# A change to a kernel

A Trainium2 kernel in raw Bass. Each change is traced through the code before it is run; then its result is given, and at the end why.

## The inputs

From the reference program:

~~~python
kernel_name = 'mk_metaformer_d2_conv_nhwc1024_r4_0cff22'
~~~

The reference program's inputs, by name, type and shape:

~~~text
x: float32 [4, 24, 16, 256]
L0_conv_W_qkv: float32 [256, 768]
L0_conv_W_proj: float32 [256, 256]
L0_conv_b_proj: float32 [256]
L0_ffn_gate_w: float32 [256, 8]
L0_ffn_gate_b: float32 [8]
L0_ffn_w1: float32 [8, 256, 1024]
L0_ffn_b1: float32 [8, 1024]
L0_ffn_w2: float32 [8, 1024, 256]
L0_ffn_b2: float32 [8, 256]
L1_conv_W_qkv: float32 [256, 768]
L1_conv_W_proj: float32 [256, 256]
L1_conv_b_proj: float32 [256]
L1_ffn_router_w: float32 [256, 8]
L1_ffn_W1: float32 [8, 256, 1344]
L1_ffn_b1: float32 [8, 1344]
L1_ffn_W2: float32 [8, 672, 256]
L1_ffn_b2: float32 [8, 256]
~~~

## The kernel

This version passes the check below. Parts that the changes do not touch are left out, as marked.

~~~python
from contextlib import ExitStack
import concourse.bass as bass
from concourse import mybir
F32 = mybir.dt.float32
F32R = mybir.dt.float32r
BF16 = mybir.dt.bfloat16
I32 = mybir.dt.int32
ALU = mybir.AluOpType
ACT = mybir.ActivationFunctionType
AX = mybir.AxisListType
P = 128
B, N, PIX, C = 4, 24, 16, 256
BN = B * N
TOKENS = B * N * PIX
TILES = TOKENS // P
KC = C // P
HEADS, HD = 16, 16
HPH = P // HD
GROUP = 4
HGROUPS = HEADS // GROUP
NPT = P // PIX
E, TOPK = 8, 2
# ... lines 23 to 26 left out
TABLE = MAX_BLOCKS + 3
TAB = MAX_BLOCKS + MAX_BLOCKS % 2
ROW_CHUNKS = 4
BUSY_LOAD, BUSY_TOP, BUSY_LIST, BUSY_GATHER, BUSY_LAYER, BUSY_LAST = 32, 28, 16, 12, 18, 4
XT_BANKS = (0, 1, 2, 3, 4, 6)
SLOTS = 3
V_BANKS = (7, 4, 6)
FOLD_MM, FOLD = 3, 7
PIECES = 4
# ... lines 36 to 46 stand in the diff
LN_EPS = (1e-6, 1e-5)
class LayerSems:
    def __init__(self, sem, L):
# ... lines 50 to 100 left out
        self.silu = sem(f"silu_{L}")
        self.h = sem(f"h_{L}")
        self.hT_mm = sem(f"hT_mm_{L}")
# ... lines 104 to 110 stand in the diff
        self.e_sb = sem(f"e_sb_{L}")
        self.added = sem(f"added_{L}")
        self.y_moved = sem(f"y_moved_{L}")
        self.raw_ready = sem(f"raw_ready_{L}")
        self.first_hi = sem(f"first_hi_{L}")
        self.pool_split = sem(f"pool_split_{L}")
        self.w_hi = sem(f"w_hi_{L}")
        self.w_lo = sem(f"w_lo_{L}")
        self.moe_done = sem(f"moe_done_{L}")
def metaformer(nc, x, conv_w, ffn_w, out):
    with ExitStack() as ctx:
        def sb(name, shape, dt=F32):
            return ctx.enter_context(nc.sbuf_tensor(name, shape, dt))
# ... lines 124 to 126 left out
        bank = [banks[:, i, :] for i in range(8)]
        w_hi = sb("w_hi", [P, SLOTS, SLOT_WORDS], F32R)
        w_lo = sb("w_lo", [P, SLOTS, SLOT_WORDS], F32R)
        raw = sb("raw", [P, 2, SLOT_WORDS])
# ... lines 131 to 138 left out
        hT_hi = sb("hT_hi", [P, 8, P], F32R)
        hT_lo = sb("hT_lo", [P, 8, P], F32R)
        xT_hi = sb("xT_hi", [P, KC, P], F32R)
        xT_lo = sb("xT_lo", [P, KC, P], F32R)
        h_sb = sb("h_sb", [P, 1024])
# ... lines 144 to 147 left out
        expert_io = sb("expert_io", [P, KC * TOKENS - PAIRS * P // 2])
        onehot_row = sb("onehot_row", [P, PAIRS, P], BF16)
        wqkv = sb("wqkv", [P, KC, 3 * C + E])
# ... lines 151 to 157 stand in the diff
        probs = region_a[0:BN, 0:HEADS * BN].rearrange("p (h m) -> p h m", h=HEADS)
        qmask = region_a[:, 1536:1536 + HEADS * BN].rearrange("p (h n) -> p h n", h=HEADS)
        o_sb = region_a[0:BN, :].rearrange("p (q c) -> p q c", q=PIX)
        xnT = region_b[:, :].rearrange("p (k t) -> p k t", k=KC)
        outT = region_b[:, :].rearrange("p (k n q) -> p k n q", k=KC, q=PIX)
        v_sb = raw[0:BN, 1, 0:PIX * (C + E)].rearrange("p (q c) -> p q c", q=PIX)
# ... lines 164 to 208 left out
        tab_pieces = sb("tab_pieces", [1, TABLE], I32)
# ... lines 210 to 218 left out
        silu_g = expert_io[:, 2 * C:2 * C + FFN[1].chunk * 2]
# ... lines 220 to 223 left out
        ident = sb("ident", [P, P])
# ... lines 225 to 259 left out
        part_in = [sem(f"part_in{i}") for i in range(PIECES)]
        raw_dma = [sem(f"raw_dma{i}") for i in range(2)]
# ... lines 262 to 264 left out
        def wait_xn(eng, s, tiles):
            eng.wait_ge(s.xn, min(tiles, ACT_TILES))
            if tiles > ACT_TILES:
                eng.wait_ge(s.xn_dve, tiles - ACT_TILES)
        def register(b):
            return not isinstance(b, int)
        def after(b, n):
            return register(b) or b >= n
        def y_sb(b):
            return y_rows[:, bass.ds((b % 2) * C, C)] if register(b) else y_rows[:, (b % 2) * C:(b % 2 + 1) * C]
        def col(tab, b):
            return tab[:, bass.ds(b, 1)] if register(b) else tab[:, b:b + 1]
# ... lines 277 to 290 left out
        def block_loop(eng, step, lead, tab=None, gates=None):
# ... lines 292 to 296 left out
            if tab is not None:
                eng.wait_ge(tab, 3)
            steps(eng, 2, lead, blocks, step)
            for n in range(lead, 0, -1):
                step(blocks - n, ahead=False)
            step(blocks, ahead=False, last=True)
# ... lines 303 to 311 stand in the diff
            first, end = pieces
            def piece(i):
                with eng.If(first + i < end):
                    split(first + i)
                    if i + 1 < PIECES:
                        piece(i + 1)
                with eng.Else():
                    eng.nop()
            piece(0)
# ... lines 321 to 331 stand in the diff
                v = src.rearrange("(i p) c -> p i c", p=P)
                s = lay[L]
                for done, a, b in ((s.x_in0, 0, 2), (s.x_in1, 2, 4), (s.x_in2, 4, 8), (s.x_in3, 8, 12)):
                    sp.dma_start(xres[:, a:b, :], v[:, a:b, :]).then_inc(done, 16)
            def load_conv(L):
                w_qkv, w_proj, b_proj = conv_w[L]
                sp.dma_start(wqkv[:, :, 0:3 * C], w_qkv.rearrange("(k p) n -> p k n", p=P)).then_inc(lay[L].conv_in, 16)
                sp.dma_start(wproj[:, :, 0:C], w_proj.rearrange("(k p) n -> p k n", p=P)).then_inc(lay[L].conv_in, 16)
                sp.dma_start(bproj[:, :], b_proj.partition_broadcast(P)).then_inc(lay[L].conv_in, 16)
            def load_route(L):
                router, router_b = ffn_w[L][0:2]
                sp.dma_start(wroute[:, :, :], router.rearrange("(k p) n -> p k n", p=P)).then_inc(lay[L].route_in, 16)
                sp.dma_start(b_col[:, :], conv_w[L][2].rearrange("(k p) -> p k", p=P), allow_slow_non_contiguous=True).then_inc(lay[L].route_in, 16)
                if router_b is not None:
                    sp.dma_start(broute[:, :], router_b.partition_broadcast(P)).then_inc(lay[L].route_in, 16)
            def load_seed(L, e):
# ... lines 348 to 354 stand in the diff
                sp.wait_ge(seed_dma, 16 * seeds[0])
                sp.sem_inc(seed_in, 1)
            def load_expert(L, e, half):
# ... lines 358 to 368 stand in the diff
                        sp.wait_ge(lay[L].w_lo, PIECES * (e - 2) + pieces)
                        if pieces == -(-f.wide // (WORDS[L] // PIECES)):
# ... lines 371 to 387 stand in the diff
                sp.wait_ge(raw_dma[half], 16 * loads[half])
                sp.sem_inc(lay[L].raw_ready, 1)
            loads = [0, 0]
# ... lines 391 to 394 left out
            for L in range(2):
# ... lines 396 to 402 left out
                for g in range(3):
                    sp.wait_ge(s.xn2, 4 * (g + 1))
                    sp.dma_start(xn_v[:, 4 * g:4 * g + 4, :], xn2[:, 4 * g:4 * g + 4, :]).then_inc(s.store, 16)
                    sp.dma_start(dst[:, 4 * g:4 * g + 4, :], xres[:, 4 * g:4 * g + 4, :]).then_inc(s.store, 16)
                sp.wait_ge(s.store, 6 * 16)
# ... lines 408 to 414 left out
                sp.wait_ge(s.gathered, 16)
                load_expert(L, SLOTS + 1, 1)
                expert_loaded(L, 1)
                if L == 0:
                    load_conv(1)
                    sp.wait_ge(s.lg, 1)
# ... lines 421 to 424 left out
                for e in range(E - 2, E):
                    sp.wait_ge(s.w_lo, PIECES * e + 1)
                    load_seed(L, e)
                    seed_loaded()
                if L == 0:
                    sp.wait_ge(s.w_lo, PIECES * E)
                    load_expert(1, 0, 0)
                    sp.wait_ge(s.moe_done, 1)
                    load_x(1, mid_dram)
            sp.wait_ge(lay[1].tab, 2)
            sp.wait_ge(lay[1].added, 16 * block_count(sp))
            sp.sem_inc(lay[1].moe_done, 1)
        @block.gpsimd
        def _(pool):
            cc = [0]
            def made(ins):
                cc[0] += 1
                ins.then_inc(made_seq, 1)
                pool.wait_ge(made_seq, cc[0])
# ... lines 444 to 467 left out
            made(pool.tensor_copy(iota[:, :], iota_i[:, :]))
            made(pool.tensor_scalar(expert_m8[:, :], iota[:, 0:E], float(E), None, ALU.subtract))
            made(pool.iota(token_i[:, :], pattern=[[P, TILES]], base=0, channel_multiplier=0))
            made(pool.tensor_copy(tile_first[:, :], token_i[:, :]))
            made(pool.iota(token_i[:, 0:1], pattern=[[0, 1]], base=1, channel_multiplier=1))
            made(pool.tensor_copy(token_id[:, :], token_i[:, 0:1]))
            made(pool.tensor_copy(iota_bf[:, :], iota_i[:, :]))
# ... lines 475 to 482 stand in the diff
            for L in range(2):
                s = lay[L]
                w = WORDS[L] // PIECES
# ... lines 486 to 491 stand in the diff
                pool.wait_ge(s.blk_hot, 1)
                blk_value(nc.gpsimd, 1, tile_first[:, :].unsqueeze(1).to_broadcast([P, TOPK, TILES])
# ... lines 494 to 498 left out
                def gather(b):
                    if after(b, 2):
                        pool.wait_ge(s.xT_mm, b)
                        pool.wait_ge(s.gathered, 16 * (b - 1))
                        pool.tensor_copy(gcol[:, :], col(gather_tab, b)).then_inc(s.gcol, 1)
                        pool.wait_ge(s.gcol, b - 1)
                        pool.sem_inc(rows_go, 1)
                    rows = gcol[:, :] if after(b, 2) else gather_tab[:, b:b + 1]
                    pool.indirect_dma_start(out=xg if after(b, 1) else xg_first, out_offset=None, in_=xn_dram,
                                            in_offset=bass.IndirectOffsetOnAxis(ap=rows, axis=0)
                                            ).then_inc(s.gathered if after(b, 1) else s.gathered_first, 16)
                def scatter(b):
# ... lines 511 to 514 left out
                    pool.tensor_copy(scol[:, :], col(scatter_tab, b)).then_inc(s.scol, 1)
# ... lines 516 to 529 left out
                def last_scatter(b):
                    pool.wait_ge(s.gathered, 16 * b)
                    pool.tensor_copy(gcol[:, :], col(scatter_tab, b)).then_inc(s.scol, 1)
# ... lines 533 to 552 left out
        def _(act):
            for L in range(2):
                s, f = lay[L], FFN[L]
                def deviations(g, second):
                    act.wait_ge(s.var, TILES * second + 4 * (g + 1))
                    nc.scalar.activation(std[:, 4 * g:4 * g + 4], mean_var[:, 4 * g:4 * g + 4, 1], ACT.Sqrt
                                         ).then_inc(s.std, 1)
                def first_high(p, end):
# ... lines 561 to 567 stand in the diff
                    act.wait_ge(lay[0].moe_done, 1)
                    first_high(0, PIECES)
                for g in range(3):
                    deviations(g, 0)
                    for i in range(4 * g - 4, 4 * g):
                        if 0 <= i < ACT_TILES:
                            act.wait_ge(s.rstd, g)
                            nc.scalar.activation(xn[:, i, :], xres[:, i, :], ACT.Identity,
                                                 bias=less_mean[:, i:i + 1], scale=rstd[:, i:i + 1]
# ... lines 577 to 582 left out
                def values_out(j):
                    if L == 1 and j == 0:
                        act.wait_ge(lay[0].store, 96)
                    for q in (2 * j, 2 * j + 1):
                        act.wait_ge(s.v_mm, q + 1)
                        nc.scalar.copy(v_sb[:, q, :], bank[V_BANKS[q % 3]][0:BN, 0:C + E]).then_inc(s.v, 1)
                def exponentials(g):
                    act.wait_ge(s.sub, g + 1)
                    for h in range(GROUP * g, GROUP * (g + 1)):
                        o = (h - GROUP * g) * BN
                        exps = nc.scalar.activation(probs[:, h, :], bank[g][0:BN, o:o + BN], ACT.Exp,
                                                    bias=less_max[:, h:h + 1], accum_out=row_sum[:, h:h + 1])
# ... lines 595 to 646 left out
                for g in range(3):
# ... lines 648 to 652 left out
                    for i in range(4 * g, 4 * g + 4):
                        nc.scalar.activation(xn2[:, i, :], xres[:, i, :], ACT.Identity,
                                             bias=less_mean[:, i:i + 1], scale=rstd[:, i:i + 1]).then_inc(s.xn2, 1)
                act.wait_ge(s.top2, 1)
                if L == 0:
# ... lines 658 to 664 stand in the diff
                        act.wait_ge(s.h_mm, f.chunks * b)
                    nc.scalar.copy(xT_hi[:, :, :], bank[7][:, 0:C].rearrange("p (k s) -> p k s", k=KC)
                                   ).then_inc(s.xT_hi, 1)
                def expert_of(b):
                    return act.value_load(col(tab_e, b), min_val=0, max_val=E - 1)
                def seed(b, e):
                    act.wait_ge(seed_in, e + (E * L + 1))
                    if after(b, 1):
                        act.wait_ge(s.h, 2 * b)
                    nc.scalar.copy(banks[:, 0:f.chunks, 0:f.chunk],
                                   seed_row(L, e % SLOTS)[:, 0:f.wide].rearrange("p (c n) -> p c n", c=f.chunks)
                                   ).then_inc(s.seeded, 1)
# ... lines 677 to 698 stand in the diff
                    for j in range(2):
                        if L == 0 and j == 1 and ahead:
                            e_next = expert_of(b + 1)
                            pieces = piece_range(act, b)
                        act.wait_ge(s.h_mm, f.chunks * b + j + 1)
                        if L == 0:
                            if after(b, 1):
                                act.wait_ge(s.hT_mm, 2 * b)
                            nc.scalar.activation(h_sb[:, f.chunk * j:f.chunk * (j + 1)], bank[j][:, 0:f.chunk],
                                                 ACT.Silu).then_inc(s.h, 1)
                        else:
                            if after(b, 1):
# ... lines 711 to 724 stand in the diff
                block_loop(act, step, 1, s.tab)
        @block.vector
        def _(dve):
# ... lines 728 to 730 left out
            for L in range(2):
# ... lines 732 to 740 left out
                def stats_of(tiles, eps):
# ... lines 742 to 747 left out
                    nc.vector.tensor_scalar(mean_var[:, a:b, 1], mean_var[:, a:b, 1], eps, None,
                                            ALU.add).then_inc(s.var, len(tiles))
                def reciprocals(g, second):
                    dve.wait_ge(s.std, 3 * second + g + 1)
                    tiles = slice(4 * g, 4 * g + 4)
                    chain(nc.vector.reciprocal(rstd[:, tiles], std[:, tiles]))
                    nc.vector.scalar_tensor_tensor(out=less_mean[:, tiles], in0=mean_var[:, tiles, 0], scalar=-1.0,
                                                   in1=rstd[:, tiles], op0=ALU.mult, op1=ALU.mult).then_inc(s.rstd, 1)
                def normalise(i, dst, done):
                    nc.vector.tensor_scalar(dst[:, i, :], xres[:, i, :], mean_var[:, i, 0:1], rstd[:, i:i + 1],
                                            ALU.subtract, ALU.mult).then_inc(done, 1)
# ... lines 759 to 762 left out
                def x_here(j):
                    dve.wait_ge((s.x_in0, s.x_in1, s.x_in2, s.x_in2, s.x_in3, s.x_in3)[j], 16)
                    if L == 1:
                        tiles = slice(2 * j, 2 * j + 2)
# ... lines 767 to 967 left out
                chain(nc.vector.tensor_tensor(gate[:, 1, :], small[:, 0, :], gate[:, 0, :], ALU.mult))
                for v in range(2):
                    chain(nc.vector.tensor_copy(gate_part[:, v, :, :], gate[:, :, :]))
                    chain(nc.vector.tensor_tensor(gate[:, :, :], gate[:, :, :], gate_part[:, v, :, :], ALU.subtract))
# ... lines 972 to 989 stand in the diff
                    if after(b, 1):
                        dve.wait_ge(s.e_sb, b)
                    nc.vector.tensor_scalar(gated_bias[:, :], seed_row(L, e % SLOTS)[:, f.wide:f.wide + C],
                                            col(gate_tab, b), None, ALU.mult).then_inc(s.gated, 1)
# ... lines 994 to 997 left out
                done, due, free = blk_e[:, 1, :], blk_e[:, 2, 0:TABLE - 3], blk_e[:, 3, :]
# ... lines 999 to 1014 left out
                def last_onehot(b):
                    nc.vector.scalar_tensor_tensor(out=last_rel[:, :], in0=tile_first[:, :], scalar=-1.0,
                                                   in1=col(id_sb[:, 0, :], b).to_broadcast([P, TILES]),
                                                   op0=ALU.mult, op1=ALU.add).then_inc(last_hot, 1)
                    dve.wait_ge(last_hot, 1)
                    for a, tiles in ((512, slice(0, 4)), (2048, slice(4, TILES))):
                        n = tiles.stop - tiles.start
                        nc.vector.tensor_tensor(region_b[:, a:a + n * P].rearrange("p (i t) -> p i t", i=n),
                                                iota[:, :].unsqueeze(1).to_broadcast([P, n, P]),
                                                last_rel[:, tiles].unsqueeze(2).to_broadcast([P, n, P]),
# ... lines 1025 to 1041 stand in the diff
                    if L == 1 and not last:
# ... lines 1043 to 1055 stand in the diff
                        dve.wait_ge(s.e_mm, b)
# ... lines 1057 to 1070 stand in the diff
        def _(pe):
            def product(out, hi, lo, w_high, w_low, first, last, onto=False):
                pe.matmul(out, hi, w_high, start=first, stop=False, skip_group_check=onto)
                pe.matmul(out, hi, w_low, start=False, stop=False, skip_group_check=onto)
                return pe.matmul(out, lo, w_high, start=False, stop=last, skip_group_check=onto)
# ... lines 1076 to 1083 left out
            for L in range(2):
                s, f = lay[L], FFN[L]
                pe.wait_ge(s.route_in, 48 if L == 0 else 32)
                for k in range(KC):
                    mm = pe.matmul(bank[5][:, 0:E], all_ones[:, :], wroute[:, k, :], start=(k == 0), stop=(k == KC - 1))
                mm.then_inc(fold_mm, 1)
                for j in range(6):
                    wait_xn(pe, s, 2 * j + 2)
                    for i in range(2):
                        for k in range(KC):
                            mm = pe.transpose(bank[XT_BANKS[j]][:, (2 * i + k) * P:(2 * i + k + 1) * P],
                                              xn[:, 2 * j + i, k * P:(k + 1) * P], ident[:, :])
                    mm.then_inc(s.xnT_mm, 1)
                def values(j):
                    for q in (2 * j, 2 * j + 1):
# ... lines 1099 to 1102 left out
                        for k in range(KC):
                            of_pixel = xnT[:, k, :].rearrange("p (n q) -> p q n", q=PIX)[:, q, :]
                            mm = pe.matmul(bank[V_BANKS[q % 3]][0:BN, 0:C + E], of_pixel,
                                           wqkv[:, k, 2 * C:3 * C + E], start=(k == 0), stop=(k == KC - 1))
                        mm.then_inc(s.v_mm, 1)
                def scores(g):
# ... lines 1109 to 1111 left out
                    for h in range(GROUP * g, GROUP * (g + 1)):
                        o = (h - GROUP * g) * BN
                        mm = pe.matmul(bank[g][0:BN, o:o + BN], qmask[:, h, :], kT[:, h // HPH, :],
                                       start=False, stop=(h % GROUP == GROUP - 1))
                    mm.then_inc(s.s_mm, 1)
                def attn_transpose(g):
                    pe.wait_ge(s.attn, g + 1)
                    for h in range(GROUP * g, GROUP * (g + 1)):
                        o = (h - GROUP * g) * BN
                        mm = pe.transpose(bank[g][0:BN, o:o + BN], probs[:, h, :], ident[0:BN, 0:BN])
                    mm.then_inc(s.aT_mm, 1)
# ... lines 1123 to 1165 left out
                for j in range(8):
# ... lines 1167 to 1173 left out
                    mm.then_inc(s.av_mm, 1)
                for j in range(8):
# ... lines 1176 to 1181 left out
                    for q in range(4):
                        mm = pe.transpose(bank[4 + j % 4][:, q * BN:(q + 1) * BN], o_sb[:, q0 + q, k * P:(k + 1) * P],
                                          ident[0:BN, 0:BN])
                    mm.then_inc(s.oT_mm, 1)
# ... lines 1186 to 1188 left out
                for j in range(6):
                    if j >= 4:
                        pe.wait_ge(s.attn, HGROUPS + j - 3)
                    for i in range(2):
                        n = NPT * (2 * j + i)
                        for k in range(KC):
                            mm = pe.matmul(bank[2 * (j % 4) + i][:, 0:C + E], outT[:, k, n:n + NPT, :], wproj[:, k, :],
                                           start=(k == 0), stop=(k == KC - 1))
                    mm.then_inc(s.y_mm, 1)
# ... lines 1198 to 1208 left out
                for j in range(PAIRS):
                    if j % (PAIRS // ROW_CHUNKS) == 0:
                        pe.wait_ge(s.hot_rows, j // (PAIRS // ROW_CHUNKS) + 2)
                    mm = pe.matmul(bank[5][:, 0:2 * TAB], onehot_row[:, j, :],
                                   onehot_blk[:, j, 0:2, :].rearrange("p v b -> p (v b)"),
                                   start=(j == 0), stop=(j == PAIRS - 1))
                mm.then_inc(s.tab_mm, 1)
# ... lines 1216 to 1221 left out
                def x_transpose(b):
                    rows = xg if after(b, 1) else xg_first
                    if after(b, 1):
                        pe.wait_ge(s.gathered, 16 * b)
                        pe.wait_ge(s.xT_lo, b)
                    else:
                        pe.wait_ge(s.gathered_first, 16)
# ... lines 1229 to 1235 stand in the diff
                def first_product(b, e):
                    pe.wait_ge(s.xT_lo, b + 1)
                    pe.wait_ge(s.w_lo, e * PIECES + PIECES)
                    high, _ = expert_views(w_hi, L, e % SLOTS)
                    low, _ = expert_views(w_lo, L, e % SLOTS)
                    pe.wait_ge(s.seeded, b + 1)
                    for c in order:
                        cs = slice(c * f.chunk, (c + 1) * f.chunk)
                        for k in range(KC):
                            mm = product(bank[c][:, 0:f.chunk], xT_hi[:, k, :], xT_lo[:, k, :], high[:, k, cs],
                                         low[:, k, cs], False, k == KC - 1, onto=True)
                        mm.then_inc(s.h_mm, 1)
                def h_transpose(b):
                    for j in range(2):
# ... lines 1250 to 1271 stand in the diff
                        e_old = expert_of(b - 1)
                    e_new = expert_of(b + 1)
                    x_transpose(b + 1)
                    if after(b, 1):
# ... lines 1276 to 1284 left out
                for j in range(PAIRS):
                    mm = pe.matmul(bank[6][:, 0:3 * TAB], onehot_row[:, j, :],
                                   onehot_blk[:, j, 2:5, :].rearrange("p v b -> p (v b)"),
                                   start=(j == 0), stop=(j == PAIRS - 1))
                mm.then_inc(s.tab_mm, 1)
# ... lines 1290 to 1297 left out
                if L == 0:
# ... lines 1299 to 1301 left out
                    for j in range(6):
                        for i in range(2):
                            mm = pe.matmul(bank[XT_BANKS[j]][:, i * C:(i + 1) * C], last_rows[2 * j + i], xg,
                                           start=True, stop=True)
                        mm.then_inc(rows_mm, 1)
# ... lines 1307 to 1310 left out
def kernel(**inputs):
# ... lines 1312 to 1323 left out
    ffn_w = [(d['L0_ffn_gate_w'], d['L0_ffn_gate_b'], d['L0_ffn_w1'], d['L0_ffn_b1'], d['L0_ffn_w2'], d['L0_ffn_b2']),
# ... lines 1325 to 1328 left out
~~~

## The check

Each version is built for the chip and then run in the instruction-level simulator with its race detector on. The run must end, and the outputs must be finite and agree with the reference within bounds. A version can fail by a data race, a semaphore race, a deadlock, NaN or inf, wrong values, a read of memory that it has not written, or a refusal by the build. The simulator fills memory that was never written with NaN and refuses most reads of bytes that still belong to an earlier tile.

## Change 1, to the kernel above

~~~diff
--- before.py
+++ after.py
@@ -36,11 +36,14 @@
 NEG = -1.0e30
 BIG_ROW = 4096
 class Ffn:
-    def __init__(self, wide, kt, kh, chunk):
-        self.wide, self.kt, self.kh, self.chunk, self.chunks = wide, kt, kh, chunk, wide // chunk
-        self.bias_row = int(kh < P)
-        self.seed_wide = wide + (0 if self.bias_row else C)
-FFN = [Ffn(wide=1024, kt=8, kh=128, chunk=512), Ffn(wide=1344, kt=6, kh=112, chunk=336)]
+    def __init__(self, wide, full, tail, first_tiles, chunk):
+        self.wide, self.full, self.tail, self.chunk, self.chunks = wide, full, tail, chunk, wide // chunk
+        self.kt = full + int(tail > 0)
+        self.hidden = full * P + tail
+        self.tiles = (slice(0, first_tiles), slice(first_tiles, self.kt))
+        self.seed_wide = wide + (0 if tail else C)
+FFN = [Ffn(wide=1024, full=8, tail=0, first_tiles=4, chunk=512), Ffn(wide=1344, full=5, tail=32, first_tiles=2, chunk=336)]
+STACK_LOW, STACK_BIAS_LOW, STACK_ROWS = 64, 96, 98
 WORDS = [KC * f.wide + f.kt * C for f in FFN]
 SLOT_WORDS = max(WORDS)
 SEED_WIDE = max(f.seed_wide for f in FFN)
@@ -104,7 +107,7 @@
         self.hT_hi = sem(f"hT_hi_{L}")
         self.hT_lo = sem(f"hT_lo_{L}")
         self.e_mm = sem(f"e_mm_{L}")
-        if FFN[L].bias_row:
+        if FFN[L].tail:
             self.bias_hot = sem(f"bias_hot_{L}")
         else:
             self.gated = sem(f"gated_{L}")
@@ -151,7 +154,7 @@
         wproj = sb("wproj", [P, KC, C + E])
         bproj = sb("bproj", [P, C])
         gated_bias = sb("gated_bias", [P, C])
-        bias_rows = sb("bias_rows", [P, 2, P])
+        one_rows = sb("one_rows", [P, P])
         wroute = sb("wroute", [P, KC, E])
         broute = sb("broute", [P, E])
         xn = region_a[:, 0:TILES * C].rearrange("p (i c) -> p i c", i=TILES)
@@ -303,9 +306,9 @@
         def piece_range(eng, b):
             if not after(b, 2):
                 return None
-            first = eng.value_load(col(tab_pieces, b - 2), min_val=0, max_val=PIECES * (E - SLOTS))
-            end = eng.value_load(col(tab_pieces, b - 1), min_val=0, max_val=PIECES * (E - SLOTS))
-            return first, end
+            return pieces_before(eng, b - 1), pieces_before(eng, b)
+        def pieces_before(eng, b):
+            return eng.value_load(col(tab_pieces, b - 1), min_val=0, max_val=PIECES * (E - SLOTS))
         def for_pieces(eng, pieces, split):
             if pieces is None:
                 return
@@ -321,11 +324,20 @@
         def expert_views(w, L, slot):
             f = FFN[L]
             w1 = w[:, slot, 0:KC * f.wide].rearrange("p (k n) -> p k n", k=KC)
-            w2 = w[0:f.kh + f.bias_row, slot, KC * f.wide:KC * f.wide + f.kt * C].rearrange("p (k n) -> p k n", k=f.kt)
+            w2 = w[:, slot, KC * f.wide:KC * f.wide + f.kt * C].rearrange("p (k n) -> p k n", k=f.kt)
             return w1, w2
         def seed_row(L, slot):
             wide = FFN[L].seed_wide
             return seed_rows[:, 0:SLOTS * wide].rearrange("p (s n) -> p s n", s=SLOTS)[:, slot, :]
+        def piece_parts(L, q, low):
+            tail_words = C if FFN[L].tail else 0
+            w = (WORDS[L] - tail_words) // PIECES
+            parts = [(slice(0, P), bass.ds((q % PIECES) * w, w))]
+            if tail_words:
+                n = C // PIECES
+                rows = slice(STACK_LOW, STACK_BIAS_LOW + 1) if low else slice(0, STACK_ROWS)
+                parts.append((rows, bass.ds((q % PIECES) * n + PIECES * w, n)))
+            return parts
         @block.sync
         def _(sp):
             def load_x(L, src):
@@ -348,7 +360,7 @@
                 row, wide = seed_row(L, e % SLOTS), FFN[L].wide
                 sp.dma_start(row[:, 0:wide], ffn_w[L][3][e].partition_broadcast(P)).then_inc(seed_dma, 16)
                 seeds[0] += 1
-                if not FFN[L].bias_row:
+                if not FFN[L].tail:
                     sp.dma_start(row[:, wide:wide + C], ffn_w[L][5][e].partition_broadcast(P)).then_inc(seed_dma, 16)
                     seeds[0] += 1
             def seed_loaded():
@@ -358,11 +370,16 @@
                 f = FFN[L]
                 w1, w2 = expert_views(raw, L, half)
                 src1 = ffn_w[L][2][e].rearrange("(k p) n -> p k n", p=P)
-                src2 = ffn_w[L][4][e].rearrange("(k p) n -> p k n", p=f.kh)
+                src2 = ffn_w[L][4][e][0:f.full * P, :].rearrange("(k p) n -> p k n", p=P)
                 kt2 = f.kt // 2
                 parts = ((w1[:, 0, :], src1[:, 0, :], f.wide), (w1[:, 1, :], src1[:, 1, :], KC * f.wide),
-                         (w2[0:f.kh, 0:kt2, :], src2[:, 0:kt2, :], KC * f.wide + kt2 * C),
-                         (w2[0:f.kh, kt2:, :], src2[:, kt2:, :], WORDS[L]))
+                         (w2[:, 0:kt2, :], src2[:, 0:kt2, :], KC * f.wide + kt2 * C),
+                         (w2[:, kt2:f.full, :], src2[:, kt2:, :], WORDS[L]))
+                stacked = []
+                if f.tail:
+                    rest = ffn_w[L][4][e][f.full * P:, :]
+                    stacked = [(w2[n * f.tail:(n + 1) * f.tail, f.full, :], rest) for n in range(STACK_BIAS_LOW // f.tail)]
+                    stacked.append((w2[STACK_BIAS_LOW:STACK_ROWS, f.full, :], ffn_w[L][5][e].partition_broadcast(STACK_ROWS - STACK_BIAS_LOW)))
                 for part, (to, src, end) in enumerate(parts):
                     pieces = -(-end // (WORDS[L] // PIECES))
                     if e >= SLOTS + 2:
@@ -371,17 +388,13 @@
                             load_seed(L, e - 2)
                     elif 1 <= e <= SLOTS:
                         sp.wait_ge(lay[L].pool_split, PIECES * (e - 1) + pieces)
-                    bias = f.bias_row and part == 2
-                    if e < SLOTS:
-                        sp.dma_start(to, src).then_inc(part_in[part], 16)
-                        if bias:
-                            sp.dma_start(w2[f.kh:, 0, :], ffn_w[L][5][e:e + 1, :]).then_inc(part_in[part], 16)
-                    else:
-                        sp.dma_start(to, src).then_inc(raw_dma[half], 16)
-                        loads[half] += 1
-                        if bias:
-                            sp.dma_start(w2[f.kh:, 0, :], ffn_w[L][5][e:e + 1, :]).then_inc(raw_dma[half], 16)
-                            loads[half] += 1
+                    done = part_in[part] if e < SLOTS else raw_dma[half]
+                    sp.dma_start(to, src).then_inc(done, 16)
+                    if part == PIECES - 1:
+                        for to, src in stacked:
+                            sp.dma_start(to, src).then_inc(done, 16)
+                    if e >= SLOTS:
+                        loads[half] += 1 + len(stacked) * (part == PIECES - 1)
                     if e >= SLOTS + 2 and pieces == -(-f.wide // (WORDS[L] // PIECES)):
                         seed_loaded()
             def expert_loaded(L, half):
@@ -475,8 +488,7 @@
             if SLOT_WORDS > WORDS[0]:
                 made(pool.memset(raw[:, :, WORDS[0]:SLOT_WORDS], 0.0))
             made(pool.memset(gather_tab[:, TAB:TABLE], 0))
-            made(pool.memset(bias_rows[:, 0, :], 1.0))
-            made(pool.memset(bias_rows[:, 1, :], 0.0))
+            made(pool.memset(one_rows[:, :], 1.0))
             made(pool.memset(scan_keep[:, :, :], 1.0))
             made(pool.memset(scan_keep[:, :, 0:1], 0.0))
             pool.sem_inc(const_done, 1)
@@ -486,6 +498,12 @@
                 for q in range(PIECES * SLOTS):
                     e, at = q // PIECES, slice((q % PIECES) * w, (q % PIECES + 1) * w)
                     pool.wait_ge(s.first_hi, q + 1)
+                    if FFN[L].tail and q % PIECES == PIECES - 1:
+                        at = slice(at.start, WORDS[L] - C)
+                        stack = (slice(STACK_LOW, STACK_BIAS_LOW + 1), slice(WORDS[L] - C, WORDS[L]))
+                        pool.wait_ge(s.pool_split, q)
+                        made(pool.tensor_tensor(w_hi[stack[0], e, stack[1]], raw[stack[0], 0, stack[1]],
+                                                w_hi[stack[0], e, stack[1]].bitcast(F32), ALU.subtract))
                     pool.tensor_tensor(w_lo[:, e, at], raw[:, 0, at], w_hi[:, e, at].bitcast(F32), ALU.subtract
                                        ).then_inc(s.pool_split, 1)
                 pool.wait_ge(s.pool_split, PIECES * SLOTS)
@@ -561,7 +579,7 @@
                     for q in range(p, end):
                         w = WORDS[L] // PIECES
                         at = slice((q % PIECES) * w, (q % PIECES + 1) * w)
-                        there = (1 + (f.bias_row and q % PIECES == 2)) * (q // PIECES + 1)
+                        there = (5 if f.tail and q % PIECES == PIECES - 1 else 1) * (q // PIECES + 1)
                         act.wait_ge(part_in[q % PIECES], 16 * (SLOTS * L + there))
                         nc.scalar.copy(w_hi[:, q // PIECES, at], raw[:, 0, at]).then_inc(s.first_hi, 1)
                 if L == 1:
@@ -658,7 +676,9 @@
                     nc.scalar.activation(prob8[:, :, :], prob8[:, :, :], ACT.Exp).then_inc(s.exp8, 1)
                 nc.scalar.activation(small[:, 0, :], small[:, 0, :], ACT.Exp).then_inc(s.exp8, 1)
                 act.wait_ge(s.tab, 2)
-                half = f.kt // 2
+                if f.tail:
+                    nc.scalar.copy(bank[5][STACK_BIAS_LOW:P, 3 * P:4 * P], one_rows[STACK_BIAS_LOW:P, :]
+                                   ).then_inc(s.bias_hot, 1)
                 def xT_high(b):
                     act.wait_ge(s.xT_mm, b + 1)
                     if after(b, 1):
@@ -677,22 +697,20 @@
                 def split(q, b):
                     act.wait_ge(s.e_mm, b - 1)
                     act.wait_ge(s.raw_ready, q // PIECES + 1)
-                    w = WORDS[L] // PIECES
-                    at = bass.ds((q % PIECES) * w, w)
-                    nc.scalar.copy(w_hi[:, (q // PIECES) % SLOTS, at], raw[:, (q // PIECES) % 2, at]
-                                   ).then_inc(s.w_hi, 1)
+                    for rows, at in piece_parts(L, q, 0):
+                        copy = nc.scalar.copy(w_hi[rows, (q // PIECES) % SLOTS, at], raw[rows, (q // PIECES) % 2, at])
+                    copy.then_inc(s.w_hi, 1)
                 def step(b, ahead=True, last=False):
                     if after(b, 1):
                         for j in range(2):
                             act.wait_ge(s.hT_mm, 2 * b - 1 + j)
-                            if f.bias_row and not register(b) and b == 1 and j == 0:
-                                nc.scalar.copy(hT_hi[96:P, 0, :], bias_rows[96:P, 0, :]).then_inc(s.bias_hot, 1)
-                                nc.scalar.copy(hT_lo[96:P, 0, :], bias_rows[96:P, 1, :]).then_inc(s.bias_hot, 1)
-                                act.wait_ge(s.bias_hot, 2)
+                            if f.tail and not register(b) and b == 1 and j == 1:
+                                act.wait_ge(s.bias_hot, 1)
                             if after(b, 2):
                                 act.wait_ge(s.e_mm, b - 1)
-                            nc.scalar.copy(hT_hi[0:f.kh, half * j:half * (j + 1), :],
-                                           bank[4 + j][0:f.kh, 0:half * P].rearrange("p (k s) -> p k s", s=P)
+                            part = f.tiles[j]
+                            nc.scalar.copy(hT_hi[:, part, :], bank[4 + j][:, 0:(part.stop - part.start) * P]
+                                           .rearrange("p (k s) -> p k s", s=P)
                                            ).then_inc(s.hT_hi, 1)
                     if last:
                         return
@@ -711,14 +729,18 @@
                                 act.wait_ge(s.h, 2 * b)
                             nc.scalar.activation(silu_g[:, f.chunk * j:f.chunk * (j + 1)], bank[2 + j][:, 0:f.chunk],
                                                  ACT.Silu).then_inc(s.silu, 1)
+                            if ahead and after(b, 2):
+                                pieces = (pieces_before(act, b - 1),) if j == 0 else (pieces[0], pieces_before(act, b))
                     if not ahead:
                         return
                     if L == 1:
+                        if after(b, 2):
+                            for_pieces(act, pieces, lambda q: split(q, b))
                         e_next = expert_of(b + 1)
-                        pieces = piece_range(act, b)
                     xT_high(b + 1)
                     seed(b + 1, e_next)
-                    for_pieces(act, pieces, lambda q: split(q, b))
+                    if L == 0:
+                        for_pieces(act, pieces, lambda q: split(q, b))
                 act.wait_ge(swept, 4 * (L + 1))
                 seed(0, expert_of(0))
                 xT_high(0)
@@ -972,18 +994,18 @@
                 nc.vector.tensor_copy(gate_part[:, 2, :, :], gate[:, :, :]).then_inc(s.blk_hot, 1)
                 dve.wait_ge(s.pool_split, PIECES * SLOTS)
                 dve.sem_inc(s.w_lo, PIECES * SLOTS)
-                half = f.kt // 2
                 def xT_low(b):
                     dve.wait_ge(s.xT_hi, b + 1)
                     nc.vector.tensor_tensor(xT_lo[:, :, :], bank[7][:, 0:C].rearrange("p (k s) -> p k s", k=KC),
                                             xT_hi[:, :, :].bitcast(F32), ALU.subtract).then_inc(s.xT_lo, 1)
                 def split(q):
                     dve.wait_ge(s.w_hi, q + 1)
-                    w = WORDS[L] // PIECES
-                    at = bass.ds((q % PIECES) * w, w)
                     slot = (q // PIECES) % SLOTS
-                    nc.vector.tensor_tensor(w_lo[:, slot, at], raw[:, (q // PIECES) % 2, at],
-                                            w_hi[:, slot, at].bitcast(F32), ALU.subtract).then_inc(s.w_lo, 1)
+                    for n, (rows, at) in enumerate(piece_parts(L, q, 1)):
+                        low = (w_lo, w_hi)[n][rows, slot, at]
+                        less = nc.vector.tensor_tensor(low, raw[rows, (q // PIECES) % 2, at],
+                                                       w_hi[rows, slot, at].bitcast(F32), ALU.subtract)
+                    less.then_inc(s.w_lo, 1)
                 def gate_bias(b):
                     e = dve.value_load(col(tab_e, b), min_val=0, max_val=E - 1)
                     dve.wait_ge(seed_in, e + (E * L + 1))
@@ -1025,17 +1047,22 @@
                                                 ALU.is_equal).then_inc(last_hot, 1)
                 def tables(b, ahead):
                     pieces = piece_range(dve, b) if ahead else None
-                    if after(b, 1) and not f.bias_row:
+                    if after(b, 1):
                         gate_bias(b - 1)
                     return pieces
                 def step(b, ahead=True, last=False):
                     if after(b, 1):
                         for j in range(2):
                             dve.wait_ge(s.hT_hi, 2 * b - 1 + j)
-                            part = slice(half * j, half * (j + 1))
-                            nc.vector.tensor_tensor(hT_lo[0:f.kh, part, :],
-                                                    bank[4 + j][0:f.kh, 0:half * P].rearrange("p (k s) -> p k s", s=P),
-                                                    hT_hi[0:f.kh, part, :].bitcast(F32), ALU.subtract
+                            part = f.tiles[j]
+                            if f.tail and j == 1:
+                                rows = slice(f.tail, 2 * f.tail)
+                                nc.vector.tensor_tensor(hT_hi[rows, f.full, :], bank[5][rows, 3 * P:4 * P],
+                                                        hT_hi[rows, f.full, :].bitcast(F32), ALU.subtract)
+                                part = slice(part.start, f.full)
+                            nc.vector.tensor_tensor(hT_lo[:, part, :], bank[4 + j][:, 0:(part.stop - part.start) * P]
+                                                    .rearrange("p (k s) -> p k s", s=P),
+                                                    hT_hi[:, part, :].bitcast(F32), ALU.subtract
                                                     ).then_inc(s.hT_lo, 1)
                     if L == 0:
                         pieces = tables(b, ahead)
@@ -1043,13 +1070,22 @@
                         for j in range(2):
                             dve.wait_ge(s.silu, 2 * b + j + 1)
                             dve.wait_ge(s.h_mm, f.chunks * b + 3 + j)
+                            if j == 1:
+                                again = STACK_BIAS_LOW // f.tail - 1
+                                nc.vector.tensor_tensor(
+                                    h_sb[:, f.hidden:f.hidden + again * f.tail].rearrange("p (r n) -> p r n", r=again),
+                                    bank[1][:, f.chunk - f.tail:f.chunk].unsqueeze(1).to_broadcast([P, again, f.tail]),
+                                    silu_g[:, f.hidden - f.tail:f.hidden].unsqueeze(1).to_broadcast([P, again, f.tail]),
+                                    ALU.mult)
                             nc.vector.tensor_tensor(h_sb[:, f.chunk * j:f.chunk * (j + 1)], bank[j][:, 0:f.chunk],
                                                     silu_g[:, f.chunk * j:f.chunk * (j + 1)], ALU.mult
                                                     ).then_inc(s.h, 1)
+                            if ahead and after(b, 2):
+                                pieces = (pieces_before(dve, b - 1),) if j == 0 else (pieces[0], pieces_before(dve, b))
                     if ahead:
                         xT_low(b + 1)
-                    if L == 1:
-                        pieces = tables(b, ahead)
+                    if L == 1 and ahead and after(b, 2):
+                        for_pieces(dve, pieces, split)
                     if last and L == 0:
                         last_onehot(b - 1)
                     if after(b, 1):
@@ -1057,14 +1093,14 @@
                         if after(b, 3):
                             dve.wait_ge(s.y_moved, b - 2)
                         rows = xg if last else y_sb(b - 1)
-                        if f.bias_row:
+                        if f.tail:
                             nc.vector.tensor_scalar(rows, bank[6][:, 0:C], col(gate_tab, b - 1), None,
                                                     ALU.mult).then_inc(s.e_sb, 1)
                         else:
                             nc.vector.scalar_tensor_tensor(out=rows, in0=bank[6][:, 0:C],
                                                            scalar=col(gate_tab, b - 1), in1=gated_bias[:, :],
                                                            op0=ALU.mult, op1=ALU.add).then_inc(s.e_sb, 1)
-                    if ahead:
+                    if ahead and L == 0:
                         for_pieces(dve, pieces, split)
                 block_loop(dve, step, 1, gates=gates)
         @block.tensor
@@ -1229,7 +1265,6 @@
                     for k in range(KC):
                         mm = pe.transpose(bank[7][:, k * P:(k + 1) * P], rows[:, k * P:(k + 1) * P], ident[:, :])
                     mm.then_inc(s.xT_mm, 1)
-                half = f.kt // 2
                 order = (0, 1) if L == 0 else (2, 3, 0, 1)
                 def expert_of(b):
                     return pe.value_load(col(tab_e, b), min_val=0, max_val=E - 1)
@@ -1250,22 +1285,28 @@
                         pe.wait_ge(s.h, 2 * b + 1 + j)
                         if after(b, 1):
                             pe.wait_ge(s.hT_lo, 2 * b - 1 + j)
-                        for k in range(half):
-                            o = (j * half + k) * f.kh
-                            mm = pe.transpose(bank[4 + j][0:f.kh, k * P:(k + 1) * P], h_sb[:, o:o + f.kh],
-                                              ident[:, :])
+                        for k in range(f.tiles[j].start, f.tiles[j].stop):
+                            rows, o = P, (k - f.tiles[j].start) * P
+                            tile = h_sb[:, k * P:(k + 1) * P]
+                            if k == f.full:
+                                rows = STACK_BIAS_LOW
+                                tile = h_sb[:, k * P:k * P + rows]
+                            mm = pe.transpose(bank[4 + j][0:rows, o:o + P], tile, ident[:, :])
                         mm.then_inc(s.hT_mm, 1)
                 def second_product(b, e):
                     _, high = expert_views(w_hi, L, e % SLOTS)
                     _, low = expert_views(w_lo, L, e % SLOTS)
                     if after(b, 1):
                         pe.wait_ge(s.e_sb, b)
-                    for k in range(f.kt):
-                        if k % half == 0:
-                            pe.wait_ge(s.hT_lo, 2 * b + 1 + k // half)
-                        rows = f.kh + (f.bias_row if k == 0 else 0)
-                        mm = product(bank[6][:, 0:C], hT_hi[0:rows, k, :], hT_lo[0:rows, k, :], high[0:rows, k, :],
-                                     low[0:rows, k, :], k == 0, k == f.kt - 1)
+                    for k in range(f.full):
+                        for j in range(2):
+                            if k == f.tiles[j].start:
+                                pe.wait_ge(s.hT_lo, 2 * b + 1 + j)
+                        mm = product(bank[6][:, 0:C], hT_hi[:, k, :], hT_lo[:, k, :], high[:, k, :], low[:, k, :],
+                                     k == 0, k == f.kt - 1)
+                    if f.tail:
+                        mm = pe.matmul(bank[6][:, 0:C], hT_hi[0:STACK_ROWS, f.full, :], high[0:STACK_ROWS, f.full, :],
+                                       start=False, stop=True)
                     mm.then_inc(s.e_mm, 1)
                 def step(b):
                     if after(b, 1):
~~~

### Trace

1. Hunks in order.
- `Ffn`: layer 1 gets `full=5, tail=32, kt=6, hidden=672`, tiles 0:2 and 2:6; layer 0 gets `full=8`, tiles 0:4 and 4:8. `WORDS` stays 4096 and 4224. Stack rows are 64, 96, 98.
- `bias_hot`/`gated` keyed on `tail`; `one_rows` replaces `bias_rows`.
- `piece_range` is split into `pieces_before`.
- `expert_views`: `w2` spans 128 partitions. New `piece_parts`.
- `load_seed` keyed on `tail`; `load_expert` adds stacked DMAs on the last part; `loads`, `part_in`, `raw_dma`.
- Pool: memset `one_rows`; in-place subtract on `w_hi` rows 64:97.
- ACT: `there`; ones into `bank[5]`; `split`; `hT_hi` copy; layer 1 split moved ahead of `xT_high`.
- DVE: `split`; `tables`; in-place `hT_hi` subtract; extra `h_sb` write; order of `for_pieces`.
- PE: `h_transpose`, `second_product`.

2. Names and shapes. `tables` now calls `gate_bias` (`s.gated`) unguarded, but the layer 1 call `pieces = tables(b, ahead)` is removed, so only layer 0, which owns `gated`, reaches it. `pieces` in layer 1 is set and used under the same `ahead and after(b, 2)`. `src2` has 5 k-tiles, `kt2 = 3`, so `w2[:, 3:5]` matches `src2[:, 3:]`. Engine operands start at partitions 64 (33 rows), 32 (32 rows), 96 (32 rows) and 0 (98 rows); each start is quadrant-aligned, and two SBUF inputs share their start. The PSUM write is fp32 from ScalarE, which is legal. `again = 2`, so `h_sb` is written to column 736 of 1024.

3. DMA counts. `stacked` holds 96 // 32 = 3 copies plus the bias, so part 3 has 5 DMAs. After layer 0, `part_in[3]` is 48. Layer 1, q = 3 waits 16·(3+5) = 128, q = 7 waits 208, q = 11 waits 288: full counts. Parts 0 to 2 wait 16·(3+e+1), one DMA each. The next expert's part 3 waits `pool_split >= 4(e-1)+4`, after ACT's wait, so no later DMA fills the count early. `loads[half]` rises 1+1+1+5 = 8, matching 8 DMAs.

4. Unwritten rows. Stack rows 98:128 of `raw[:, 0, 3968:4224]` are read by `first_high`. Words 4096 up were memset to 0; words 3968:4096 hold layer 0 weights. Both are written and finite. `split` reads only rows 0:98.

5. Does the SP's overwrite of `raw` respect the new pieces? SP keeps width 1056: part ends 1344, 2688, 3456, 4224 give pieces 2, 3, 4, 4. `piece_parts` has w = 3968/4 = 992. Part 0 (0:1344) needs 2 pieces (1984); part 1 (to 2688) needs 3 (2976); parts 2 and 3 wait all 4. Every tail slice lies in part 3's region, written after all four. The printed waits cover the reads.

6. Pool in-place subtract. At q = 3 it waits `first_hi >= 4` and `pool_split >= 3`; `made` waits for completion before the `w_lo` op over 3168:3968, whose increment releases SP and DVE. Rows 64:96 become w low, row 96 bias low, row 97 stays bias high. `w_lo` words 3968 up are not read by `second_product`, whose loop stops at `f.full`.

7. Values of the stacked matmul. `hT_hi` rows 0:32 hi, 32:64 lo (after DVE), 64:96 hi, 96:128 ones. Weights: hi, hi, lo, bias low, bias high. The sum is hi·hi + lo·hi + hi·lo + bias. The group starts at k = 0; `k == f.kt - 1` is never true in layer 1, so only the tail matmul stops. The broadcast source `bank[1][:, 304:336]` is hidden 640:672, as is `silu_g[:, 640:672]`. In `h_transpose`, j = 0 reads columns 0:256 (inside 336), and j = 1 reads 256:736 after `h >= 2b+2`.

8. Ones in `bank[5][96:128, 384:512]`. The ACT copy follows `act.wait_ge(s.tab, 2)`. PE's earlier table matmul writes `bank[5][:, 0:2*TAB]`; which reads of that bank `tab` covers is in lines left out. The transposes write rows 0:96 of those columns and whole columns 0:384, which do not accumulate onto the ones. Is ACT's copy ordered before PE's first `bank[5]` transpose? That transpose waits `s.h >= 2`, raised by DVE after `s.silu >= 2`, raised by later ACT instructions. The copy's own completion is awaited only at `bias_hot`, b = 1, j = 1, which covers ACT's read but comes after PE's writes. The bytes are disjoint, the bank and quadrant 3 shared; the order rests on ScalarE's FIFO queue, which the Trainium skill ("PSUM — Partial Sum Buffer") states as strict FIFO. Small risk.

9. ACT `split`: two copies, only `copy` (the last) carries `w_hi`. DVE then reads the first copy's output after `w_hi >= q+1`. The order rests on the first copy finishing before the second on one FIFO queue. The same holds for DVE's `less`, for the unsignalled `hT_hi[32:64, 5]` subtract before the `hT_lo` increment, and for the `h_sb[:, 672:736]` write before `s.h`. In each pair the two instructions touch disjoint bytes, so no same-engine read-after-write arises. The Trainium skill ("VectorE: DVE Perf Modes") warns of that hazard for dependent pairs; none is added. The `h_sb` pair reads `bank[1]` and `silu_g` only.

10. Reuse across blocks. ACT rewrites `hT_hi[:, 2:6]` at step b after `hT_mm >= 2b` and `e_mm >= b-1`; `e_mm` rides the tail matmul, last in program order, after `hT_lo`. PE rewrites `bank[5]` after `hT_lo >= 2b`. DVE's new `h_sb` write has the same guard need as its chunk 1 neighbour: at step b DVE has waited `hT_hi >= 2b`, which follows `hT_mm >= 2b`, so the old transposes are done.

11. Deadlock from the moved splits, layer 1. ACT step b: `split` waits `e_mm >= b-1` (already waited) and `raw_ready`, now before `xT_high(b+1)`. DVE step b: `xT_low(b+1)` waits `xT_hi >= b+2`, after ACT's splits, then DVE splits wait `w_hi`, already raised. Could `raw_ready` for a piece of step b need `w_lo` that DVE raises in step b? Expert e's load waits `w_lo >= 4(e-2)+pieces`. A step covers at most 4 pieces, contiguous, so q in expert e and the pieces of e-2 lie at least 5 apart, finished in an earlier step. The offset of `q // PIECES` against expert number depends on `tab_pieces`, built in lines left out; `max_val = 20` counts from 0 while `w_lo` starts at 12, and that mapping is unchanged. `raw_ready` for experts 3 and 4 follows `gathered >= 16`, met before step 2. DVE's split now precedes `e_sb`, which waits nothing it blocks: of ACT, DVE's step b−1 needs only step b−1.

12. Slot overwrite by the earlier split: ACT still waits `e_mm >= b-1` before writing `w_hi`, and DVE's `w_lo` write follows `w_hi`. The guard is intact, though DVE no longer passes `e_mm >= b` first; the pieces of step b are those ACT writes under `e_mm >= b-1`, in the same slot.

13. Weighing. Counts, shapes and values agree, and no fault is certain. The riskiest new access is PE's read of `hT_hi[32:64, 5, :]`, written by an unsignalled DVE op and closed by `pe.wait_ge(s.hT_lo, 2 * b + 1 + j)` on the following DVE instruction. Next come the `bank[5]` ones and a builder refusal of new operand forms. The forecast is a pass, with a data race as the likeliest alternative.

Verdict before the run: it passes the check (chance of passing: 62 in 100).

### Result

The version passed the check.

## Why change 1 passed

A near version was refused by the build:

~~~text
AssertionError: matmul: the stationary operand (lhsT) lowers to [[1024, 128], [0, 3], [1, 32]], which must be a [K, M] pattern with exactly one free dimension (got 3 dims including the partition dim); slice or rearrange lhsT so its free dims merge (the compiler back end: "RHS AP can only have one free dimension")
  line 1092, in metaformer: @block.tensor
  line 1317, in _: step(0)
  line 1304, in step: h_transpose(b)
  line 1280, in h_transpose: mm = pe.transpose(bank[4 + j][0:rows, o:o + P], tile, ident[:, :])
~~~

From that version to this one (the hunks that bear on the fault; 5 others are left out):

~~~diff
--- before.py
+++ after.py
@@ -1066,11 +1071,20 @@
                             dve.wait_ge(s.silu, 2 * b + j + 1)
                             dve.wait_ge(s.h_mm, f.chunks * b + 3 + j)
+                            if j == 1:
+                                again = STACK_BIAS_LOW // f.tail - 1
+                                nc.vector.tensor_tensor(
+                                    h_sb[:, f.hidden:f.hidden + again * f.tail].rearrange("p (r n) -> p r n", r=again),
+                                    bank[1][:, f.chunk - f.tail:f.chunk].unsqueeze(1).to_broadcast([P, again, f.tail]),
+                                    silu_g[:, f.hidden - f.tail:f.hidden].unsqueeze(1).to_broadcast([P, again, f.tail]),
+                                    ALU.mult)
                             nc.vector.tensor_tensor(h_sb[:, f.chunk * j:f.chunk * (j + 1)], bank[j][:, 0:f.chunk],
                                                     silu_g[:, f.chunk * j:f.chunk * (j + 1)], ALU.mult
                                                     ).then_inc(s.h, 1)
+                            if ahead and after(b, 2):
+                                pieces = (pieces_before(dve, b - 1),) if j == 0 else (pieces[0], pieces_before(dve, b))
                     if ahead:
                         xT_low(b + 1)
-                    if L == 1:
-                        pieces = tables(b, ahead)
+                    if L == 1 and ahead and after(b, 2):
+                        for_pieces(dve, pieces, split)
                     if last and L == 0:
                         last_onehot(b - 1)
@@ -1277,5 +1291,5 @@
                             if k == f.full:
                                 rows = STACK_BIAS_LOW
-                                tile = h_sb[:, k * P:f.hidden].unsqueeze(1).to_broadcast([P, rows // f.tail, f.tail])
+                                tile = h_sb[:, k * P:k * P + rows]
                             mm = pe.transpose(bank[4 + j][0:rows, o:o + P], tile, ident[:, :])
                         mm.then_inc(s.hT_mm, 1)
~~~

The most breakable place is the tail transpose in `h_transpose`, which needs three copies of hidden columns 640:672 as 96 rows. The deciding rule comes from the message: a matmul's stationary operand must be a [K, M] pattern with exactly one free dimension.

The near version repeated the 32 columns inside the operand: `h_sb[:, k * P:f.hidden].unsqueeze(1).to_broadcast([P, rows // f.tail, f.tail])`. That lowers to the refused `[[1024, 128], [0, 3], [1, 32]]`: 128 partitions at a step of 1024 (the row length of `h_sb`), step 0 three times, 32 columns. The build stopped at `pe.transpose`, so no program existed.

This version reads `tile = h_sb[:, k * P:k * P + rows]`, columns 640:736, one contiguous free dimension. The copies are real data. The chunk 1 product writes 336:672, and the new DVE `tensor_tensor` under `if j == 1` writes 672:736 (`again = 96 // 32 - 1 = 2`) from `bank[1][:, 304:336]` and `silu_g[:, 640:672]`.

That write carries no increment. It is issued before the product that raises `s.h`, and PE waits `pe.wait_ge(s.h, 2 * b + 1 + j)`. The simulator accepted this order; on the chip it is not run. The plain slice without the DVE write would read stale data in columns 672:736 and likely give wrong values (not run).

The trace in hindsight. The forecast was right. Step 7 decided it by finding columns 256:736 written before the j = 1 transposes; the one-free-dimension rule was never named, only "a builder refusal of new operand forms".

Step 9 is false in "the two instructions touch disjoint bytes" for the `h_sb` pair: both read `bank[1][:, 304:336]` and `silu_g[:, 640:672]`. Only their reads overlap, which still leaves no read-after-write. Step 11 puts `raw_ready` for experts 3 and 4 after `gathered >= 16`; the printed lines show this for expert 4 (`SLOTS + 1`) only. The recounts hold: 128, 208, 288; 1344, 2688, 3456, 4224; 992.

Steps 8 and 11 rested on left-out lines (`tab`, `tab_pieces`). Steps 8 and 9 took FIFO queue order as completion order. The pass settles those doubts and the deadlock doubt for the simulator only.

To carry over. Where a change needs repeated columns as input of a `pe.transpose`, check that the operand lowers to partitions plus one free dimension; a step-0 broadcast of more than one column adds a second and is refused. Where the copies are written to SBUF instead, check that their writer is covered by the semaphore PE waits on.
